# A change to a kernel

A Trainium2 kernel in raw Bass. Each change is traced through the code before it is run; then its result is given, and at the end why.

## The inputs

From the reference program:

~~~python
kernel_name = 'mk_adaln_ffn_d2_seqx_r4_05a06f'
~~~

The reference program's inputs, by name, type and shape:

~~~text
x: float32 [16, 256, 512]
cond_2048: float32 [16, 512]
L0_cond_rms_weight: float32 [512]
L0_cond_Wk: float32 [512, 512]
L0_cond_Wo: float32 [512, 512]
L0_cond_ln_gamma: float32 [512]
L0_cond_ln_beta: float32 [512]
L0_ffn_w_gate: float32 [2048, 512]
L0_ffn_w_up: float32 [2048, 512]
L0_ffn_w_down: float32 [512, 2048]
L1_cond_W_ih: float32 [512, 1536]
L1_cond_W_hh: float32 [512, 1536]
L1_cond_b_ih: float32 [1536]
L1_cond_b_hh: float32 [1536]
L1_ffn_W: float32 [512, 512]
L1_ffn_bias: float32 [512]
L1_ffn_rw1: float32 [64, 512]
L1_ffn_rb1: float32 [64]
L1_ffn_rw2: float32 [32, 64]
L1_ffn_rb2: float32 [32]
L1_ffn_A: float32 [16, 16, 512]
L1_ffn_B: float32 [16, 512, 16]
L1_ffn_gates: float32 [16]
~~~

## The kernel

This version passes the check below. Parts that the changes do not touch are left out, as marked.

~~~python
from contextlib import ExitStack
import concourse.bass as bass
# ... lines 3 to 8 stand in the diff
ACT = mybir.ActivationFunctionType
AX_X = mybir.AxisListType.X
P = 128
B, T, D = 16, 256, 512
STEPS = P // B
TILES = T // STEPS
KD = D // P
FF = 2048
# ... lines 17 to 23 stand in the diff
BLOCKS = P // B
XRING = 8
PIECE = 1024
PIECES = 3 * FF * D // P // PIECE
# ... lines 28 to 33 stand in the diff
            return 0
        if tile >= TILES:
            return TILES * per_tile
    return tile * per_tile + more
def wait(engine, sem, value):
    if not (isinstance(value, int) and value <= 0):
        engine.wait_ge(sem, value)
def wait_apart(engine, passed):
    engine.sem_inc(passed, 1)
def blocked(ap):
    return ap.rearrange("p (n k) -> p n k", k=MXB)
# ... lines 45 to 51 stand in the diff
        def sem(name):
# ... lines 53 to 73 stand in the diff
        rw2_sb = sb("rw2_sb", [HID, EXPERTS])
        minus_half = sb("minus_half", [P, 1])
        xin, xs, xn, xg = sb("xin", [P, D]), sb("xs", [P, D]), sb("xn", [P, D]), sb("xg", [P, D])
# ... lines 77 to 82 left out
        sg, gs, inter = sg_gs[:, 0:D], sg_gs[:, D:2 * D], sb("inter", [P, D])
        fam, fe, fe16, finv = (sb(n, [P, D // MXB]) for n in ("fam", "fe", "fe16", "finv"))
        f8, f8c = sb("f8", [P, D], F8), sb("f8c", [P, D], BF16)
        qf = sb("qf", [P, D], BF16)
# ... lines 87 to 98 stand in the diff
        hid_pre, hid_sg, hid = sb("hid_pre", [P, HID]), sb("hid_sg", [P, HID]), sb("hid", [P, HID])
        hidT = sb("hidT", [HID, P])
        lg0, lg1, lg = (sb(x, [P, EXPERTS]) for x in ("lg0", "lg1", "lg"))
        top, top_at, at_f = sb("top", [P, 8]), sb("top_at", [P, 8], U32), sb("at_f", [P, 8])
        gap, share = sb("gap", [P, 2]), sb("share", [P, 2])
        c0, c1, coeff = (sb(x, [P, EXPERTS]) for x in ("c0", "c1", "coeff"))
# ... lines 105 to 137 stand in the diff
        w_kept_sc = sem("w_scale_kept")
        w_small, w_y, w_m = sem("w_scales"), sem("w_scaled"), sem("w_round")
        w_q, w_out, w_mm, w_ev = sem("w_rounded"), sem("w_quantised"), sem("w_turned"), sem("w_kept")
        c_dve = sem("consts_computed")
# ... lines 142 to 146 left out
        gate_mm, up_mm, sg_done, gs_done, inter_done = (
            sem(x) for x in ("gate_mm", "up_mm", "gate_sigmoid", "gate_silu", "inter_done"))
        f_small, f8_done, f8c_done, qf_done = sem("f_scales"), sem("f8_done"), sem("f8_clipped"), sem("qf_done")
# ... lines 150 to 162 stand in the diff
            sem(x) for x in ("route_mm", "xa_ready", "hid_pre_ready", "hid_sigmoid", "hid_ready",
# ... lines 164 to 166 left out
        passed = sem("passed")
        base_mm, y_mm, y_ok, y_stored = sem("base_mm"), sem("y_mm"), sem("y_ready"), sem("y_stored")
# ... lines 169 to 180 left out
        def count_piece(turn, u, more=0):
# ... lines 182 to 203 left out
        def _(sp):
            def piece(turn, u):
                wait(sp, w_y, count_piece(turn, u, -1))
                wait_apart(sp, passed)
                at = (turn * 2 + u) * P
                src = ffn_w[at:at + P, :] if isinstance(turn, int) else ffn_w[bass.ds(at, P), :]
                sp.dma_start(wst[u][:, :], src).then_inc(w_loaded[u], 16)
            def loads(c):
                Q, F, I, R, L = stages(c)
# ... lines 213 to 222 left out
                if F:
                    wait(sp, x1_done, count(c + 2, 1))
                    wait_apart(sp, passed)
# ... lines 226 to 260 stand in the diff
            def rows(dram, t):
                if isinstance(t, int):
                    return dram[t * P:(t + 1) * P, :]
                return dram[bass.ds(t * P, P), :]
# ... lines 265 to 278 stand in the diff
            for dst, src in first:
                act.dma_start(dst, src).then_inc(first_consts, 16)
            def load_x(p):
# ... lines 282 to 284 left out
                if p == 0:
# ... lines 286 to 295 stand in the diff
                    act.dma_start(wk_sb, WkT).then_inc(wkwo_loaded, 16)
                    act.dma_start(wo_sb, WoT).then_inc(wkwo_loaded, 16)
# ... lines 298 to 300 left out
            def piece(turn, u):
                ps = (ps_gate, ps_up)[u]
# ... lines 303 to 305 left out
            def attention(step):
# ... lines 307 to 321 left out
                nc.scalar.activation(attT[:, :], ps_route[:, :], ACT.Copy).then_inc(at_act, 1)
# ... lines 323 to 338 stand in the diff
                    act.wait_ge(gate_mm, count(f, NF, s + 1))
                    wait(act, gs_done, count(f, NF, s))
                    nc.scalar.activation(sg[:, :], ps_gate[:, :], ACT.Sigmoid).then_inc(sg_done, 1)
# ... lines 342 to 363 left out
            def after(c, s, Q, F, I, L):
# ... lines 365 to 371 left out
                if Q and s == 7:
# ... lines 373 to 375 left out
                    nc.scalar.activation(qxT[:, :, :], turn_b[:, 0:D].rearrange("p (k n) -> p k n", k=KD),
                                         ACT.Copy).then_inc(q_ev, 1)
            def slot(c, s):
                Q, F, I, R, L = stages(c)
# ... lines 380 to 399 stand in the diff
            v = nc.vector
            def scales(turn, u):
                k = count_piece(turn, u) * 4
                dve.wait_ge(w_loaded[u], (turn + 1) * 16)
                v.tensor_reduce(wam[u][:, :], blocked(wst[u][:, :]), AX_X, ALU.max,
                                apply_absolute_value=True).then_inc(w_small, 1)
# ... lines 406 to 413 left out
            def piece(turn, u):
# ... lines 415 to 427 left out
                v.scalar_tensor_tensor(wy[u], wy[u], 4 * ROUND_STEP + 6.0, wm[u], ALU.min, ALU.subtract)\
                    .then_inc(w_q, 1)
            def attention(step):
# ... lines 431 to 439 stand in the diff
                    v.tensor_tensor(sq[:, :], keys, keys, ALU.mult).then_inc(at_dve, 1)
                    v.tensor_tensor(kq[:, :], keys, qw, ALU.mult).then_inc(at_dve, 1)
# ... lines 442 to 456 left out
                if step == 4:
# ... lines 458 to 462 left out
                    v.tensor_tensor(row[2].rearrange("p (n b) -> p n b", b=B), row[1].rearrange("p (n b) -> p n b", b=B),
                                    rowr[:, :].unsqueeze(1).broadcast_to([1, BLOCKS, B]), ALU.mult).then_inc(at_dve, 1)
# ... lines 465 to 492 stand in the diff
                dve.wait_ge(small, k + 1)
                v.tensor_scalar(e[:, :].bitcast(U32), am[:, :].bitcast(U32), EXP_MASK, None,
                                ALU.bitwise_and).then_inc(small, 1)
# ... lines 496 to 501 left out
            def quant_inter(f, s):
                at = count(f, NF, s)
# ... lines 504 to 517 left out
            def others(c, s, Q, F, I, L):
# ... lines 519 to 524 left out
                if L and s == 1:
                    dve.wait_ge(hs_ok, count(l, 1, 1))
                    v.tensor_tensor(hid[:, :], hid_pre[:, :], hid_sg[:, :], ALU.mult).then_inc(hid_ok, 1)
# ... lines 528 to 537 stand in the diff
                    v.tensor_tensor(lg0[:, :], ps_logit, rb2_b[:, :], ALU.add).then_inc(l_small, 1)
                    dve.wait_ge(l_small, k + 1)
                    v.tensor_tensor(lg[:, :], lg0[:, :], gates_b[:, :], ALU.add).then_inc(l_small, 1)
# ... lines 541 to 599 left out
                if L and s == 7:
                    dve.wait_ge(y_mm, count(l, 1, 1))
                    dve.wait_ge(x1b_done, count(l, 1, 1))
                    wait(dve, y_stored, count(l, 16))
                    v.tensor_tensor(y[:, :], ps_base[:, :], x1_bias[:, :], ALU.add).then_inc(y_ok, 1)
            def slot(c, s):
# ... lines 606 to 611 stand in the diff
            scales(0, 0)
            over_pieces(dve, piece, nothing, attention, slot)
            over_tiles(dve, slot)
# ... lines 615 to 629 stand in the diff
                pool.wait_ge(w_small, count_piece(turn, u, 1) * 4)
                g.tensor_tensor(blocked(wy[u]), blocked(wst[u][:, :]), spread(winv[u][:, :]),
                                ALU.mult).then_inc(w_y, 1)
            def piece(turn, u):
# ... lines 634 to 637 left out
                g.tensor_tensor(blocked(wqn[u]), blocked(wy[u]), spread(wsc[u][:, :]), ALU.mult).then_inc(w_out, 1)
            def slot(c, s):
# ... lines 640 to 651 stand in the diff
                        pool.wait_ge(y_mm, count(l, 1, 1))
                    wait_apart(pool, passed)
                    g.tensor_copy(hT_tile[:, :, :], hT_steps[:, :, :, :].rearrange("p k s b -> p k (s b)"))\
                        .then_inc(htile, 1)
                if F and s < NF:
                    at = count(f, NF, s)
# ... lines 658 to 683 left out
                if Q and s == 6:
                    pool.wait_ge(q8c_done, count(q, 1, 1))
                    wait(pool, q_mm, count(q, 1))
                    g.tensor_tensor(blocked(qx[:, :]), blocked(q8c[:, :]), spread(qe16[:, :]),
# ... lines 688 to 695 stand in the diff
            mm, turn_ = nc.tensor.matmul, nc.tensor.transpose
# ... lines 697 to 704 left out
            def piece(turn, u):
                ps = (ps_gate, ps_up)[u]
                wait(pe, w_ev, count_piece(turn, u, -1))
                pe.wait_ge(w_out, count_piece(turn, u, 1))
                for m in range(PIECE // P):
                    last = turn_(ps[:, :].bitcast(BF16)[:, m * P:(m + 1) * P], wqn[u][:, m * P:(m + 1) * P], idb[:, :])
                last.then_inc(w_mm, 1)
            def attention(step):
                if step == 0:
                    pe.wait_ge(at_act, 1)
                    for k in range(KD):
                        last = turn_(ps_route[:, k * P:(k + 1) * P], br[:, k * P:(k + 1) * P], idf[:, :])
# ... lines 717 to 745 left out
            def gate_up(f, n):
# ... lines 747 to 749 left out
                for k in range(KD):
                    last = mm(ps_gate[:, :], qxT[:, k, :], w_ffn(0, n, k), start=k == 0, stop=k == KD - 1)
                last.then_inc(gate_mm, 1)
                wait(pe, inter_done, count(f, NF, n))
                for k in range(KD):
                    last = mm(ps_up[:, :], qxT[:, k, :], w_ffn(8, n, k), start=k == 0, stop=k == KD - 1)
                last.then_inc(up_mm, 1)
            def turn_inter(f, n):
# ... lines 758 to 763 left out
                for k in range(KD):
                    last = turn_(turn_b[:, k * P:(k + 1) * P], qf[:, k * P:(k + 1) * P], idb[:, :])
                last.then_inc(t_mm, 1)
            def down(f, n):
# ... lines 768 to 773 stand in the diff
                last.then_inc(d_mm, 1)
            def turn_x1(f):
                pe.wait_ge(x1_done, count(f, 1, 1))
                pe.wait_ge(t_ev, count(f, NF, NF))
                for k in range(KD):
                    last = turn_(ps_turn[:, k * P:(k + 1) * P], x1[:, k * P:(k + 1) * P], idf[:, :])
                last.then_inc(x_mm, 1)
            def turn_qx(q, F):
                pe.wait_ge(qx_done, count(q, 1, 1))
                wait(pe, q_ev, count(q, 1))
                if F:
                    pe.wait_ge(x_ev, count(q - 1, 1, 1))
# ... lines 786 to 798 stand in the diff
                    pe.wait_ge(htile, count(l, 1, 1))
                    wait(pe, wxaT_ok, count(l, 1))
                for k in ks:
                    last = mm(ps_route[:, 0:ROUTE], hT_tile[:, k, :], wl[:, k, D:D + ROUTE], start=k == 0,
                              stop=k == KD - 1)
                if ks[-1] == KD - 1:
                    last.then_inc(la_mm, 1)
# ... lines 806 to 810 left out
            def logits(l):
                pe.wait_ge(hidT_ok, count(l, 1, 1))
                mm(ps_logit, hidT[:, :], rw2_sb[:, :], start=True, stop=True).then_inc(lg_mm, 1)
            def turn_wxa(l):
                pe.wait_ge(wxa_ok, count(l, 1, 1))
# ... lines 816 to 909 stand in the diff
           L0_ffn_w_gate, L0_ffn_w_up, L0_ffn_w_down, L1_cond_W_ih, L1_cond_W_hh, L1_cond_b_ih, L1_cond_b_hh,
# ... lines 911 to 915 left out
    def arr(a):
        return np.asarray(a)
# ... lines 918 to 928 stand in the diff
         for w in (L0_ffn_w_gate, L0_ffn_w_up)]
        + [arr(L0_ffn_w_down).reshape(KD, P, 2, PIECE).transpose(0, 2, 1, 3).reshape(-1, PIECE)])
    mask = (np.arange(P)[:, None] % B == np.arange(P)[None, :] % B).astype(np.float32)
    pick = np.zeros((P, (2 * BLOCKS - 1) * B), np.float32)
# ... lines 933 to 945 stand in the diff
    nc = bacc.Bacc("TRN2", target_bir_lowering=False, num_devices=1)
    arrays, args = {}, {}
    for name, a in ins.items():
        a = np.ascontiguousarray(a)
# ... lines 950 to 957 stand in the diff
~~~

## The check

Each version is built for the chip and then run in the instruction-level simulator with its race detector on. The run must end, and the outputs must be finite and agree with the reference within bounds. A version can fail by a data race, a semaphore race, a deadlock, NaN or inf, wrong values, a read of memory that it has not written, or a refusal by the build. The simulator fills memory that was never written with NaN and refuses most reads of bytes that still belong to an earlier tile.

## Change 1, to the kernel above

~~~diff
--- before.py
+++ after.py
@@ -3,6 +3,7 @@
 from concourse import mybir
 F32 = mybir.dt.float32
 BF16 = mybir.dt.bfloat16
+F16 = mybir.dt.float16
 F8 = mybir.dt.float8e4
 U32 = mybir.dt.uint32
 ALU = mybir.AluOpType
@@ -17,7 +18,8 @@
 NF = FF // D
 MXB = 32
 GATES = 3 * D
-GW = 3 * P
+HB = KD * B
+GATE_R, GATE_Z, GATE_N = range(3)
 EXPERTS, RANK, HID = 16, 16, 64
 XA = EXPERTS * RANK
 ROUTE = XA + HID
@@ -28,6 +30,8 @@
 EXP_MASK = 0x7F800000
 TINY = 2.0 ** -120
 ROUND_STEP = 1.5 * 2.0 ** 22
+SCALED = 2.0 ** 13
+FILLS = 4
 def count(tile, per_tile, more=0):
     if isinstance(tile, int):
         if tile < 0:
@@ -45,7 +49,7 @@
 def spread(ap):
     return ap.unsqueeze(2).broadcast_to([P, ap.shape[1], MXB])
 def build(nc, x_steps, h0, ident, pick, block_mask, iota, rms_w, query, WkT, WoT, gamma, beta,
-          ffn_w, W_ih, W_hh, b_ih, b_hh, WL, bias, rb1, rw2T, rb2, gates, BT, x1_dram, gi_dram, out):
+          ffn_w, W_ih, W_hh, b_ih, b_hh, WL, bias, rb1, rw2T, rb2, gates, BT, x1_dram, out):
     with ExitStack() as ctx:
         def sb(name, shape, dt=F32):
             return ctx.enter_context(nc.sbuf_tensor(name, shape, dt))
@@ -53,21 +57,22 @@
             return ctx.enter_context(nc.semaphore(name))
         def bank(name):
             return ctx.enter_context(nc.psum_tensor(name, [P, 512], F32))
-        ps_gru, ps_gate, ps_up, ps_down = bank("ps_gru"), bank("ps_gate"), bank("ps_up"), bank("ps_down")
-        ps_gi, ps_base, ps_route, ps_turn = bank("ps_gi"), bank("ps_base"), bank("ps_route"), bank("ps_turn")
-        ps_h = ps_gru[:, GW:GW + P]
+        ps_rn, ps_z, ps_gate, ps_up = bank("ps_rn"), bank("ps_z"), bank("ps_gate"), bank("ps_up")
+        ps_down, ps_gi, ps_route, ps_turn = bank("ps_down"), bank("ps_gi"), bank("ps_route"), bank("ps_turn")
+        ps_base = ps_down
         turn_b = ps_turn[:, :].bitcast(BF16)
         ps_h1T = ps_route[0:HID, ROUTE:ROUTE + P]
         ps_logit = ps_route[:, ROUTE + P:ROUTE + P + EXPERTS]
         wih = sb("wih", [P, KD, GATES])
-        whh = sb("whh", [P, KD, GATES])
+        whh = sb("whh", [P, KD, 2, GATES], F16)
         wq = sb("wq", [P, PIECES, PIECE], BF16)
         wl = sb("wl", [P, KD, D + ROUTE])
         bt = sb("bt", [P, XA // P, D])
         proj = sb("proj", [P, D])
         gamma_b, beta_b, bias_b = sb("gamma_b", [P, D]), sb("beta_b", [P, D]), sb("bias_b", [P, D])
-        bi_b = sb("bi_b", [P, GATES])
-        bhn = sb("bhn", [P, P])
+        b_i, b_h = sb("b_i", [P, 3 * KD]), sb("b_h", [P, 3 * KD])
+        scale = sb("scale", [P, 4])
+        S_W, S_H, S_WH, S_INV = (scale[:, i:i + 1] for i in range(4))
         idf, idb = sb("idf", [P, P]), sb("idb", [P, P], BF16)
         iota_b = sb("iota_b", [P, EXPERTS])
         rb1_b, rb2_b, gates_b = sb("rb1_b", [P, HID]), sb("rb2_b", [P, EXPERTS]), sb("gates_b", [P, EXPERTS])
@@ -87,12 +92,12 @@
         qfT = sb("qfT", [P, NF * KD, P], BF16)
         xres, x1 = sb("xres", [P, D]), sb("x1", [P, D])
         x1T = sb("x1T", [P, KD, P])
-        gi_rows = sb("gi_rows", [P, GATES])
-        gi = sb("gi", [P, STEPS, GW])
-        h, hT = sb("h", [P, P]), sb("hT", [P, P])
-        r_pre, z_pre, hn = sb("r_pre", [P, P]), sb("z_pre", [P, P]), sb("hn", [P, P])
-        r, z, rn, n_pre, n = (sb(x, [P, P]) for x in ("r", "z", "rn", "n_pre", "n"))
-        zc, zh, cn = sb("zc", [P, P]), sb("zh", [P, P]), sb("cn", [P, P])
+        gi = sb("gi", [P, 2 * 3 * STEPS * HB])
+        h = sb("h", [P, HB])
+        hx = sb("hx", [P, KD, 2, B], F16)
+        r_half, r_pre, z_half, z_pre = (sb(x, [P, HB]) for x in ("r_half", "r_pre", "z_half", "z_pre"))
+        hn_half, hn, r, z = (sb(x, [P, HB]) for x in ("hn_half", "hn", "r", "z"))
+        rn, n_pre, n, hmn, zd = (sb(x, [P, HB]) for x in ("rn", "n_pre", "n", "hmn", "zd"))
         hT_steps, hT_tile = sb("hT_steps", [P, KD, STEPS, B]), sb("hT_tile", [P, KD, P])
         x1_in, x1_bias, y = sb("x1_in", [P, D]), sb("x1_bias", [P, D]), sb("y", [P, D])
         xa = sb("xa", [P, ROUTE])
@@ -105,33 +110,38 @@
         wxa = sb("wxa", [P, XA])
         wxaT = sb("wxaT", [P, XA // P, P])
         wst = [sb("wst0", [P, PIECE]), sg_gs[:, 0:PIECE]]
-        gi_flat = gi[:, :, :].rearrange("p s n -> p (s n)")
         qfT_flat = qfT[:, :, :].rearrange("p k n -> p (k n)")
-        wy = [gi_flat[:, u * PIECE:(u + 1) * PIECE] for u in range(2)]
-        wm = [gi_flat[:, 2 * PIECE:3 * PIECE], gi_rows[:, 0:PIECE]]
+        wy = [gi[:, u * PIECE:(u + 1) * PIECE] for u in range(2)]
+        wm = [gi[:, 2 * PIECE:3 * PIECE], sb("wm1", [P, PIECE])[:, :]]
         wqn = [qfT_flat[:, u * PIECE:(u + 1) * PIECE] for u in range(2)]
         wam, we, wnew, wsc, winv = ([sb(f"{x}{u}", [P, PIECE // MXB]) for u in range(2)]
                                     for x in ("wam", "we", "wnew", "wsc", "winv"))
         wih_flat = wih[:, :, :].rearrange("p k n -> p (k n)")
-        whh_flat = whh[:, :, :].rearrange("p k n -> p (k n)")
+        whh_flat = whh[:, :, :, :].rearrange("p k u n -> p (k u n)").bitcast(F32)
         xtile = [wih_flat[:, u * D:(u + 1) * D] for u in range(XRING)]
         wk_sb = wih_flat[:, XRING * D:XRING * D + KD * D].rearrange("p (k n) -> p k n", k=KD)
         wo_sb = whh_flat[:, 0:KD * D].rearrange("p (k n) -> p k n", k=KD)
         br, brT, keys, qw, rw_b, q_b = (whh_flat[:, KD * D + i * D:KD * D + (i + 1) * D] for i in range(6))
-        bhh_rz = whh_flat[:, KD * D + 6 * D:KD * D + 8 * D].rearrange("p (j n) -> p j n", j=KD)
         pick_sb = inter
         sq, kq = xs, xn
         attT = xg
-        maskA, A = r_pre, z_pre
+        maskA, A = sb("maskA", [P, P]), sb("A", [P, P])
         ssq, dot, ms, rinv, score = (sb(x, [P, 1]) for x in ("ssq", "dot", "ms", "rinv", "score"))
-        row = [rn[0:1, :], n_pre[0:1, :], n[0:1, :]]
+        row = [sb(f"row{u}", [1, P])[:, :] for u in range(3)]
         rowm, rows_, rowr = sb("rowm", [1, B]), sb("rows_", [1, B]), sb("rowr", [1, B])
         acol = sb("acol", [P, 1])
+        chunk_max, most = sb("chunk_max", [P, KD]), sb("most", [P, 2])
+        most_all, least, power, inverse = (sb(x, [1, 2]) for x in ("most_all", "least", "power", "inverse"))
+        scale_row, ones_row = sb("scale_row", [1, 4]), sb("ones_row", [1, P])
         first_consts, consts = sem("first_consts_loaded"), sem("consts_loaded")
-        CONSTS = 12 + KD
+        CONSTS = 13
         xt_loaded = [sem(f"xtile_loaded{u}") for u in range(XRING)]
-        wkwo_loaded, wbig_loaded, wl_loaded = sem("wk_wo_loaded"), sem("gru_weights_loaded"), sem("l_weights_loaded")
-        h0_loaded, bhn_loaded, zeroed = sem("h0_loaded"), sem("bhn_loaded"), sem("zeroed")
+        wkwo_loaded, whh_loaded, wih_loaded, wl_loaded = (
+            sem(x) for x in ("wk_wo_loaded", "whh_loaded", "wih_loaded", "l_weights_loaded"))
+        h0_loaded, filled = sem("h0_loaded"), sem("filled")
+        most_dve, most_mm, scale_mm, scale_kept = (
+            sem(x) for x in ("scale_steps", "maxima_in_rows", "scale_spread", "scale_kept"))
+        whh_hi, whh_lo = sem("whh_high_part"), sem("whh_low_part")
         summed = sem("tile_in_block_sums")
         at_pe, at_act, at_dve, at_pool = sem("att_pe"), sem("att_act"), sem("att_dve"), sem("att_pool")
         w_loaded = [sem(f"w_piece_loaded{u}") for u in range(2)]
@@ -150,13 +160,12 @@
         t_mm, t_ev, d_mm = sem("qf_turned"), sem("qfT_ready"), sem("down_mm")
         xres_loaded, x1_done, x1_stored, x_mm, x_ev = (
             sem(x) for x in ("xres_loaded", "x1_done", "x1_stored", "x1_turned", "x1T_ready"))
-        gi_mm, gi_ev, gi_stored = sem("gi_mm"), sem("gi_ready"), sem("gi_stored")
-        gi_loaded = [sem(f"gi_loaded{u}") for u in range(2)]
-        gru_mm, r_pre_ok, z_pre_ok, hn_ok, r_ok, z_ok, rn_ok, n_pre_ok, n_ok = (
-            sem(x) for x in ("gru_mm", "r_pre_ready", "z_pre_ready", "hn_ready", "r_ready", "z_ready",
-                             "rn_ready", "n_pre_ready", "n_ready"))
-        zc_ok, zh_ok, cn_ok, h_ok, h_mm, hT_ok = (
-            sem(x) for x in ("zc_ready", "zh_ready", "cn_ready", "h_ready", "h_turned", "hT_ready"))
+        gi_mm, gi_ev = sem("gi_mm"), sem("gi_ready")
+        rn_mm, z_mm, r_half_ok, z_half_ok, hn_half_ok, r_pre_ok, z_pre_ok, hn_ok = (
+            sem(x) for x in ("rn_mm", "z_mm", "r_half", "z_half", "hn_half", "r_pre_ready", "z_pre_ready", "hn_ready"))
+        r_ok, z_ok, rn_ok, n_pre_ok, n_ok, hmn_ok, zd_ok, h_ok, hx_hi, hx_ok = (
+            sem(x) for x in ("r_ready", "z_ready", "rn_ready", "n_pre_ready", "n_ready", "h_less_n_ready",
+                             "z_times_it_ready", "h_ready", "h_high_part", "h_parts_ready"))
         hcopy, htile = sem("hT_step_copied"), sem("hT_tile_ready")
         x1in_loaded, x1b_done = sem("x1_in_loaded"), sem("x1_bias_ready")
         la_mm, xa_ok, hp_ok, hs_ok, hid_ok, hidT_mm, hidT_ok, lg_mm = (
@@ -226,35 +235,11 @@
                     sp.dma_start(xres[:, :], rows(x_steps, c + 2)).then_inc(xres_loaded, 16)
             def stores(c):
                 Q, F, I, R, L = stages(c)
-                if I:
-                    sp.wait_ge(gi_ev, count(c + 1, 3, 3))
-                    wait_apart(sp, passed)
-                    wait(sp, gi_loaded[0], count(c + 1, 4 * 16))
-                    wait_apart(sp, passed)
-                    wait(sp, gi_loaded[1], count(c + 1, 4 * 16))
-                    wait_apart(sp, passed)
-                    sp.dma_start(gi_dram, gi_rows[:, :]).then_inc(gi_stored, 16)
                 if F:
                     sp.wait_ge(x1_done, count(c + 2, 1, 1))
                     wait_apart(sp, passed)
                     sp.dma_start(rows(x1_dram, c + 2), x1[:, :]).then_inc(x1_stored, 16)
-                if I:
-                    sp.wait_ge(gi_stored, count(c + 1, 16, 16))
-                    wait_apart(sp, passed)
-                    for half in range(2):
-                        if half == 1 and L:
-                            sp.wait_ge(y_ok, count(c - 1, 1, 1))
-                            wait_apart(sp, passed)
-                            sp.dma_start(rows(out, c - 1), y[:, :]).then_inc(y_stored, 16)
-                        wait(sp, h_ok, count(c, STEPS, (half + 1) * STEPS // 2))
-                        wait_apart(sp, passed)
-                        s0 = half * STEPS // 2
-                        for j in range(KD):
-                            sp.dma_start(
-                                gi[32 * j:32 * j + B, s0:s0 + STEPS // 2, :],
-                                gi_dram[s0 * B:s0 * B + P // 2, j * GW:(j + 1) * GW]
-                                .rearrange("(t b) c -> b t c", b=B)).then_inc(gi_loaded[half], 16)
-                elif L:
+                if L:
                     sp.wait_ge(y_ok, count(c - 1, 1, 1))
                     wait_apart(sp, passed)
                     sp.dma_start(rows(out, c - 1), y[:, :]).then_inc(y_stored, 16)
@@ -265,14 +250,16 @@
             def slot(c, s):
                 if s == 0 or (s == 3 and isinstance(c, int) and c == -3):
                     loads(c)
+                if isinstance(c, int) and c == -2 and s == STEPS - 2:
+                    for k in range(KD):
+                        sp.wait_ge(whh_lo, k + 1)
+                        sp.dma_start(wih[:, k, :], W_ih[:, k, :]).then_inc(wih_loaded, 16)
                 if s == STEPS - 1:
                     stores(c)
             over_pieces(sp, piece, nothing, nothing, slot)
-            sp.wait_ge(zeroed, 3)
             over_tiles(sp, slot)
             sp.wait_ge(y_stored, 16 * TILES)
             sp.wait_ge(x1_stored, 16 * TILES)
-            sp.wait_ge(gi_stored, 16 * TILES)
         @block.scalar
         def _(act):
             first = [(idf[:, :], ident), (pick_sb[:, 0:pick.shape[1]], pick)]
@@ -286,10 +273,9 @@
                     small = [(maskA[:, :], block_mask), (rw_b, rms_w.partition_broadcast(P)),
                              (q_b, query.partition_broadcast(P)), (iota_b[:, :], iota.partition_broadcast(P)),
                              (gamma_b[:, :], gamma.partition_broadcast(P)), (beta_b[:, :], beta.partition_broadcast(P)),
-                             (bias_b[:, :], bias.partition_broadcast(P)), (bi_b[:, :], b_ih.partition_broadcast(P)),
+                             (bias_b[:, :], bias.partition_broadcast(P)), (b_i[:, :], b_ih), (b_h[:, :], b_hh),
                              (rb1_b[:, :], rb1.partition_broadcast(P)), (rb2_b[:, :], rb2[0:EXPERTS].partition_broadcast(P)),
                              (gates_b[:, :], gates.partition_broadcast(P)), (rw2_sb[:, :], rw2T)]
-                    small += [(bhh_rz[:, j, :], b_hh[j * GW:j * GW + 2 * P].partition_broadcast(P)) for j in range(KD)]
                     assert len(small) == CONSTS
                     for dst, src in small:
                         act.dma_start(dst, src).then_inc(consts, 16)
@@ -323,16 +309,19 @@
                 act.wait_ge(at_pe, 6)
                 nc.scalar.activation(proj[:, :], ps_base[:, :], ACT.Copy).then_inc(at_act, 1)
                 act.wait_ge(at_act, 7)
-                act.wait_ge(c_dve, 1 + KD)
-                act.dma_start(wih[:, :, :], W_ih).then_inc(wbig_loaded, 16)
-                act.dma_start(whh[:, :, :], W_hh).then_inc(wbig_loaded, 16)
+                for k in range(KD):
+                    act.dma_start(wih[:, k, :], W_hh[:, k, :]).then_inc(whh_loaded, 16)
+                act.dma_start(h[:, :], h0).then_inc(h0_loaded, 16)
                 act.dma_start(wl[:, :, :], WL).then_inc(wl_loaded, 16)
                 act.dma_start(bt[:, :, :], BT).then_inc(wl_loaded, 16)
-                act.wait_ge(zeroed, 2)
-                for j in range(KD):
-                    act.dma_start(h[32 * j:32 * j + B, :], h0[:, j * P:(j + 1) * P]).then_inc(h0_loaded, 16)
-                    act.dma_start(bhn[32 * j:32 * j + 32, :],
-                                  b_hh[j * GW + 2 * P:(j + 1) * GW].partition_broadcast(32)).then_inc(bhn_loaded, 16)
+            def gru_weights(s):
+                if s == 2:
+                    act.wait_ge(scale_mm, 1)
+                    nc.scalar.activation(scale[:, :], ps_route[:, 0:4], ACT.Copy).then_inc(scale_kept, 1)
+                if s == 3:
+                    act.wait_ge(scale_kept, 1)
+                    for k in range(KD):
+                        nc.scalar.activation(whh[:, k, 0, :], wih[:, k, :], ACT.Copy, scale=S_W).then_inc(whh_hi, 1)
             def between(c, s, Q, F, I, L):
                 f, l = c + 2, c - 1
                 if F and s < NF:
@@ -380,20 +369,16 @@
                 if R:
                     t1 = c * STEPS + (s + 1)
                     act.wait_ge(r_pre_ok, t1)
-                    nc.scalar.activation(r[:, :], r_pre[:, :], ACT.Sigmoid).then_inc(r_ok, 1)
+                    nc.scalar.activation(r[:, :], r_pre[:, :], ACT.Sigmoid, scale=S_INV).then_inc(r_ok, 1)
+                    act.wait_ge(n_pre_ok, t1)
+                    nc.scalar.activation(n[:, :], n_pre[:, :], ACT.Tanh, scale=S_INV).then_inc(n_ok, 1)
                     act.wait_ge(z_pre_ok, t1)
-                    nc.scalar.activation(z[:, :], z_pre[:, :], ACT.Sigmoid).then_inc(z_ok, 1)
-                    act.wait_ge(n_pre_ok, t1)
-                    nc.scalar.activation(n[:, :], n_pre[:, :], ACT.Tanh).then_inc(n_ok, 1)
+                    nc.scalar.activation(z[:, :], z_pre[:, :], ACT.Sigmoid, scale=S_INV).then_inc(z_ok, 1)
+                if isinstance(c, int) and c == -2:
+                    gru_weights(s)
                 between(c, s, Q, F, I, L)
-                if R:
-                    act.wait_ge(h_mm, t1 + 1)
-                    wait(act, hcopy, c * STEPS + s)
-                    nc.scalar.activation(hT[:, :], ps_h, ACT.Copy).then_inc(hT_ok, 1)
                 after(c, s, Q, F, I, L)
             over_pieces(act, piece, load_x, attention, slot)
-            act.wait_ge(h_mm, 1)
-            nc.scalar.activation(hT[:, :], ps_h, ACT.Copy).then_inc(hT_ok, 1)
             over_tiles(act, slot)
         @block.vector
         def _(dve):
@@ -431,9 +416,7 @@
                 if step == 0:
                     dve.wait_ge(consts, 16 * CONSTS)
                     v.tensor_tensor(qw, rw_b, q_b, ALU.mult).then_inc(at_dve, 1)
-                    for j in range(KD):
-                        v.tensor_tensor(bi_b[:, j * GW:j * GW + 2 * P], bi_b[:, j * GW:j * GW + 2 * P],
-                                        bhh_rz[:, j, :], ALU.add).then_inc(c_dve, 1)
+                    v.tensor_tensor(b_i[:, 0:2 * KD], b_i[:, 0:2 * KD], b_h[:, 0:2 * KD], ALU.add).then_inc(c_dve, 1)
                 if step == 2:
                     dve.wait_ge(at_act, 3)
                     dve.wait_ge(at_dve, 1)
@@ -465,28 +448,102 @@
                 if step == 5:
                     dve.wait_ge(at_act, 5)
                     v.tensor_scalar(A[:, :], maskA[:, :], acol[:, 0:1], None, ALU.mult).then_inc(at_dve, 1)
+            def gru_weights(s):
+                if s == 0:
+                    for k in range(KD):
+                        dve.wait_ge(whh_loaded, 16 * KD)
+                        v.tensor_reduce(chunk_max[:, k:k + 1], wih[:, k, :], AX_X, ALU.max,
+                                        apply_absolute_value=True).then_inc(most_dve, 1)
+                    dve.wait_ge(most_dve, KD)
+                    v.reduce_max(most[:, 0:1], chunk_max[:, :], AX_X).then_inc(most_dve, 1)
+                    dve.wait_ge(h0_loaded, 16)
+                    v.tensor_reduce(most[:, 1:2], h[:, :], AX_X, ALU.max,
+                                    apply_absolute_value=True).then_inc(most_dve, 1)
+                if s == 1:
+                    dve.wait_ge(most_mm, 1)
+                    v.reduce_max(most_all[:, :], ps_route[0:1, 0:2 * P].rearrange("p (n k) -> p n k", k=P),
+                                 AX_X).then_inc(most_dve, 1)
+                    dve.wait_ge(most_dve, KD + 3)
+                    v.tensor_scalar(power[:, :].bitcast(U32), most_all[:, :].bitcast(U32), EXP_MASK, None,
+                                    ALU.bitwise_and).then_inc(most_dve, 1)
+                    dve.wait_ge(most_dve, KD + 4)
+                    dve.wait_ge(filled, FILLS)
+                    v.tensor_tensor(power[:, :], power[:, :], least[:, :], ALU.max).then_inc(most_dve, 1)
+                    dve.wait_ge(most_dve, KD + 5)
+                    v.reciprocal(inverse[:, :], power[:, :]).then_inc(most_dve, 1)
+                    dve.wait_ge(most_dve, KD + 6)
+                    v.tensor_scalar(scale_row[:, 0:2], inverse[:, :], SCALED, None, ALU.mult).then_inc(most_dve, 1)
+                    dve.wait_ge(most_dve, KD + 7)
+                    v.tensor_tensor(scale_row[:, 2:3], scale_row[:, 0:1], scale_row[:, 1:2],
+                                    ALU.mult).then_inc(most_dve, 1)
+                    dve.wait_ge(most_dve, KD + 8)
+                    v.reciprocal(scale_row[:, 3:4], scale_row[:, 2:3]).then_inc(most_dve, 1)
+                if s == 3:
+                    dve.wait_ge(scale_kept, 1)
+                    dve.wait_ge(c_dve, 2)
+                    v.tensor_scalar(b_i[:, :], b_i[:, :], S_WH, None, ALU.mult).then_inc(c_dve, 1)
+                    v.tensor_scalar(b_h[:, :], b_h[:, :], S_WH, None, ALU.mult).then_inc(c_dve, 1)
+                    high_part()
+                    low_part(1)
+                if s in (3, 4, 5, 6):
+                    k = s - 3
+                    dve.wait_ge(whh_hi, k + 1)
+                    v.scalar_tensor_tensor(whh[:, k, 1, :], wih[:, k, :], S_W, whh[:, k, 0, :], ALU.mult,
+                                           ALU.subtract).then_inc(whh_lo, 1)
+            def by_chunk(ap):
+                return ap.rearrange("p (k b) -> p k b", k=KD)
+            def high_part():
+                v.tensor_scalar(hx[:, :, 0, :], by_chunk(h[:, :]), S_H, None, ALU.mult).then_inc(hx_hi, 1)
+            def low_part(t1):
+                dve.wait_ge(hx_hi, t1)
+                v.scalar_tensor_tensor(hx[:, :, 1, :], by_chunk(h[:, :]), S_H, hx[:, :, 0, :], ALU.mult,
+                                       ALU.subtract).then_inc(hx_ok, 1)
+            def gi_step(c, gate, s, steps=1):
+                at = (gate * STEPS + s) * HB
+                if isinstance(c, int):
+                    at += c % 2 * 3 * STEPS * HB
+                    return gi[:, at:at + steps * HB]
+                return gi[:, bass.ds((c & 1) * (3 * STEPS * HB) + at, steps * HB)]
             def recur(c, s):
                 t1 = c * STEPS + (s + 1)
-                dve.wait_ge(gru_mm, t1)
-                if s % (STEPS // 2) == 0:
-                    dve.wait_ge(gi_loaded[s // (STEPS // 2)], (c + 1) * (16 * KD))
-                v.tensor_tensor(r_pre[:, :], ps_gru[:, 0:P], gi[:, s, 0:P], ALU.add).then_inc(r_pre_ok, 1)
-                v.tensor_tensor(z_pre[:, :], ps_gru[:, P:2 * P], gi[:, s, P:2 * P], ALU.add).then_inc(z_pre_ok, 1)
-                v.tensor_tensor(hn[:, :], ps_gru[:, 2 * P:GW], bhn[:, :], ALU.add).then_inc(hn_ok, 1)
+                high, low = (lambda ps, g: ps[:, g * 2 * HB:(g + 1) * 2 * HB]
+                             .rearrange("p (k u b) -> p k u b", k=KD, u=2)[:, :, u, :] for u in range(2))
+                if s == 0:
+                    dve.wait_ge(gi_ev, count(c, 3, 3))
+                dve.wait_ge(rn_mm, t1)
+                v.tensor_tensor(by_chunk(r_half[:, :]), high(ps_rn, 0), by_chunk(gi_step(c, GATE_R, s)),
+                                ALU.add).then_inc(r_half_ok, 1)
+                v.tensor_tensor(by_chunk(hn_half[:, :]), high(ps_rn, 1),
+                                b_h[:, 2 * KD:3 * KD].unsqueeze(2).broadcast_to([P, KD, B]),
+                                ALU.add).then_inc(hn_half_ok, 1)
+                dve.wait_ge(r_half_ok, t1)
+                v.tensor_tensor(by_chunk(r_pre[:, :]), low(ps_rn, 0), by_chunk(r_half[:, :]),
+                                ALU.add).then_inc(r_pre_ok, 1)
+                dve.wait_ge(hn_half_ok, t1)
+                v.tensor_tensor(by_chunk(hn[:, :]), low(ps_rn, 1), by_chunk(hn_half[:, :]),
+                                ALU.add).then_inc(hn_ok, 1)
                 dve.wait_ge(hn_ok, t1)
                 dve.wait_ge(r_ok, t1)
                 v.tensor_tensor(rn[:, :], r[:, :], hn[:, :], ALU.mult).then_inc(rn_ok, 1)
+                dve.wait_ge(z_mm, t1)
+                v.tensor_tensor(by_chunk(z_half[:, :]), high(ps_z, 0), by_chunk(gi_step(c, GATE_Z, s)),
+                                ALU.add).then_inc(z_half_ok, 1)
                 dve.wait_ge(rn_ok, t1)
-                v.tensor_tensor(n_pre[:, :], rn[:, :], gi[:, s, 2 * P:GW], ALU.add).then_inc(n_pre_ok, 1)
+                v.tensor_tensor(n_pre[:, :], rn[:, :], gi_step(c, GATE_N, s), ALU.add).then_inc(n_pre_ok, 1)
+                dve.wait_ge(z_half_ok, t1)
+                v.tensor_tensor(by_chunk(z_pre[:, :]), low(ps_z, 0), by_chunk(z_half[:, :]),
+                                ALU.add).then_inc(z_pre_ok, 1)
+                dve.wait_ge(n_ok, t1)
+                v.tensor_tensor(hmn[:, :], h[:, :], n[:, :], ALU.subtract).then_inc(hmn_ok, 1)
+                dve.wait_ge(hmn_ok, t1)
                 dve.wait_ge(z_ok, t1)
-                v.tensor_scalar(zc[:, :], z[:, :], -1.0, 1.0, ALU.mult, ALU.add).then_inc(zc_ok, 1)
-                v.tensor_tensor(zh[:, :], z[:, :], h[:, :], ALU.mult).then_inc(zh_ok, 1)
-                dve.wait_ge(zc_ok, t1)
-                dve.wait_ge(n_ok, t1)
-                v.tensor_tensor(cn[:, :], zc[:, :], n[:, :], ALU.mult).then_inc(cn_ok, 1)
-                dve.wait_ge(zh_ok, t1)
-                dve.wait_ge(cn_ok, t1)
-                v.tensor_tensor(h[:, :], cn[:, :], zh[:, :], ALU.add).then_inc(h_ok, 1)
+                v.tensor_tensor(zd[:, :], z[:, :], hmn[:, :], ALU.mult).then_inc(zd_ok, 1)
+                dve.wait_ge(zd_ok, t1)
+                wait(dve, hcopy, c * STEPS + s)
+                v.tensor_tensor(h[:, :], zd[:, :], n[:, :], ALU.add).then_inc(h_ok, 1)
+                dve.wait_ge(h_ok, t1)
+                high_part()
+                low_part(t1 + 1)
             def mx_scales(small, k, src, am, e, e16, inv, used, used_n):
                 v.tensor_reduce(am[:, :], blocked(src[:, :]), AX_X, ALU.max,
                                 apply_absolute_value=True).then_inc(small, 1)
@@ -528,10 +585,11 @@
                 if I and s in (2, 4, 6):
                     g = s // 2 - 1
                     dve.wait_ge(gi_mm, count(i, 3, g + 1))
-                    if g == 0:
-                        wait(dve, gi_stored, count(i, 16))
-                    v.tensor_tensor(gi_rows[:, g * D:(g + 1) * D], ps_gi[:, :], bi_b[:, g * D:(g + 1) * D],
-                                    ALU.add).then_inc(gi_ev, 1)
+                    v.scalar_tensor_tensor(
+                        gi_step(i, g, 0, STEPS).rearrange("p (t k b) -> p t k b", t=STEPS, k=KD),
+                        ps_gi[:, :].rearrange("p (k t b) -> p t k b", k=KD, t=STEPS), S_WH,
+                        b_i[:, g * KD:(g + 1) * KD].unsqueeze(1).unsqueeze(3).broadcast_to([P, STEPS, KD, B]),
+                        ALU.mult, ALU.add).then_inc(gi_ev, 1)
                 if L and s == 3:
                     dve.wait_ge(lg_mm, count(l, 1, 1))
                     k = count(l, 8)
@@ -606,6 +664,8 @@
                 Q, F, I, R, L = stages(c)
                 if R:
                     recur(c, s)
+                if isinstance(c, int) and c == -2:
+                    gru_weights(s)
                 others(c, s, Q, F, I, L)
             dve.wait_ge(first_consts, 32)
             v.tensor_copy(idb[:, :], idf[:, :]).then_inc(c_dve, 1)
@@ -615,15 +675,17 @@
         @block.gpsimd
         def _(pool):
             g = nc.gpsimd
-            g.memset(h[:, :], 0.0).then_inc(zeroed, 1)
-            g.memset(minus_half[:, :], -0.5).then_inc(zeroed, 1)
+            g.memset(minus_half[:, :], -0.5).then_inc(filled, 1)
+            g.memset(ones_row[:, :], 1.0).then_inc(filled, 1)
+            g.memset(least[:, 0:1], 2.0 ** -40).then_inc(filled, 1)
+            g.memset(least[:, 1:2], 1.0).then_inc(filled, 1)
             def attention(step):
                 if step != 2:
                     return
                 pool.wait_ge(at_dve, 4)
                 g.tensor_scalar(ms[:, :], ssq[:, :], 1.0 / D, 1e-6, ALU.mult, ALU.add).then_inc(at_pool, 1)
                 pool.wait_ge(at_pool, 1)
-                pool.wait_ge(zeroed, 2)
+                pool.wait_ge(filled, 1)
                 g.tensor_tensor(rinv[:, :], ms[:, :], minus_half[:, :], ALU.pow).then_inc(at_pool, 1)
             def scale_piece(turn, u):
                 wait(pool, w_out, count_piece(turn, u, -1))
@@ -640,12 +702,12 @@
                 Q, F, I, R, L = stages(c)
                 q, f, l = c + 3, c + 2, c - 1
                 if R:
-                    pool.wait_ge(hT_ok, c * STEPS + (s + 2))
+                    pool.wait_ge(h_ok, c * STEPS + (s + 1))
                     if s == 0:
                         wait(pool, htile, count(c, 1))
                     wait_apart(pool, passed)
-                    g.tensor_copy(hT_steps[:, :, s, :],
-                                  hT[:, :].rearrange("p (k b) -> p k b", k=KD)[:, :, 0:B]).then_inc(hcopy, 1)
+                    g.tensor_copy(hT_steps[:, :, s, :], h[:, :].rearrange("p (k b) -> p k b", k=KD))\
+                        .then_inc(hcopy, 1)
                 if R and s == STEPS - 1:
                     pool.wait_ge(hcopy, c * STEPS + STEPS)
                     if L:
@@ -688,8 +750,6 @@
                                     ALU.mult).then_inc(qx_done, 1)
             scale_piece(0, 0)
             over_pieces(pool, piece, nothing, attention, slot)
-            pool.wait_ge(w_out, PIECES)
-            g.memset(gi[:, :, :], 0.0).then_inc(zeroed, 1)
             over_tiles(pool, slot)
         @block.tensor
         def _(pe):
@@ -768,6 +828,7 @@
                 pe.wait_ge(t_ev, count(f, NF, n + 1))
                 if n == 0:
                     wait(pe, x1_done, count(f, 1))
+                    wait(pe, y_ok, count(f - 3, 1, 1))
                 for k in range(KD):
                     i = n * KD + k
                     last = mm(ps_down[:, :], qfT[:, i, :], w_down(i), start=i == 0, stop=i == NF * KD - 1)
@@ -786,13 +847,15 @@
                 for k in range(KD):
                     last = turn_(turn_b[:, k * P:(k + 1) * P], qx[:, k * P:(k + 1) * P], idb[:, :])
                 last.then_inc(q_mm, 1)
-            def x_wih(i, n, ks):
-                if ks[0] == 0:
+            def x_wih(i, n, js):
+                if js[0] == 0:
                     pe.wait_ge(x_ev, count(i, 1, 1))
                     wait(pe, gi_ev, count(i, 3, n))
-                for k in ks:
-                    last = mm(ps_gi[:, :], x1T[:, k, :], wih[:, k, n * D:(n + 1) * D], start=k == 0, stop=k == KD - 1)
-                if ks[-1] == KD - 1:
+                for j in js:
+                    for k in range(KD):
+                        last = mm(ps_gi[:, j * P:(j + 1) * P], wih[:, k, n * D + j * P:n * D + (j + 1) * P],
+                                  x1T[:, k, :], start=k == 0, stop=k == KD - 1)
+                if js[-1] == KD - 1:
                     last.then_inc(gi_mm, 1)
             def route(l, ks):
                 if ks[0] == 0:
@@ -816,94 +879,91 @@
                 for m in range(XA // P):
                     last = turn_(ps_route[:, m * P:(m + 1) * P], wxa[:, m * P:(m + 1) * P], idf[:, :])
                 last.then_inc(wxa_mm, 1)
-            def base(l, k):
-                if k == 0:
-                    pe.wait_ge(htile, count(l, 1, 1))
-                    wait(pe, y_ok, count(l, 1))
-                mm(ps_base[:, :], hT_tile[:, k, :], wl[:, k, 0:D], start=k == 0, stop=False)
+            def base(l, F):
+                pe.wait_ge(htile, count(l, 1, 1))
+                if F:
+                    pe.wait_ge(x1_done, count(l + 3, 1, 1))
+                wait(pe, y_ok, count(l, 1))
+                for k in range(KD):
+                    mm(ps_base[:, :], hT_tile[:, k, :], wl[:, k, 0:D], start=k == 0, stop=False)
             def experts(l, m):
                 if m == 0:
                     pe.wait_ge(wxaT_ok, count(l, 1, 1))
                 last = mm(ps_base[:, :], wxaT[:, m, :], bt[:, m, :], start=False, stop=m == XA // P - 1)
                 if m == XA // P - 1:
                     last.then_inc(y_mm, 1)
-            def first_part(c, s, Q, F, I, L):
+            x_parts = {1: ((0, (0, 1)),), 2: ((0, (2, 3)),), 3: ((1, (0, 1)),), 4: ((1, (2, 3)),),
+                       5: ((2, (0, 1)),), 6: ((2, (2, 3)),)}
+            def others(c, s, Q, F, I, L):
                 f, i, l = c + 2, c + 1, c - 1
                 if F:
                     if s < NF:
                         gate_up(f, s)
                     if 1 <= s <= NF:
                         turn_inter(f, s - 1)
+                    if s == 4:
+                        down(f, 0)
                     if s == 5:
                         down(f, 1)
+                        down(f, 2)
                     if s == 6:
                         down(f, 3)
-                    if s == 7:
-                        turn_x1(f)
                 if L:
                     if s == 0:
-                        route(l, (0, 1))
-                    if s == 6:
-                        turn_wxa(l)
-                    if s == 7:
-                        base(l, 2)
-                        base(l, 3)
-                        experts(l, 0)
-                if I:
-                    if 1 <= s <= 3:
-                        x_wih(i, (0, 0, 1)[s - 1], ((0,), (2,), (0,))[s - 1])
-                    if s == 4:
-                        x_wih(i, 1, (2, 3))
-                    if s == 5:
-                        x_wih(i, 2, (0, 1))
-                    if s == 6:
-                        x_wih(i, 2, (2, 3))
-            def second_part(c, s, Q, F, I, L):
-                f, i, l = c + 2, c + 1, c - 1
-                if I and 1 <= s <= 3:
-                    x_wih(i, (0, 0, 1)[s - 1], ((1,), (3,), (1,))[s - 1])
-                if F and s == 4:
-                    down(f, 0)
-                if F and s == 5:
-                    down(f, 2)
-                if L:
-                    if s == 0:
-                        route(l, (2, 3))
+                        route(l, range(KD))
                     if s == 2:
                         turn_hid(l)
                     if s == 3:
                         logits(l)
-                    if s == 4:
-                        base(l, 0)
                     if s == 6:
-                        base(l, 1)
-                    if s == 7:
+                        turn_wxa(l)
+                if I:
+                    for n, js in x_parts.get(s, ()):
+                        x_wih(i, n, js)
+                if s == 7:
+                    if F:
+                        turn_x1(f)
+                    if L:
+                        base(l, F)
+                        experts(l, 0)
                         experts(l, 1)
-                if Q and s == 7:
-                    turn_qx(c + 3, F)
+                    if Q:
+                        turn_qx(c + 3, F)
+            def state_products(ps, at, gate):
+                for j in range(KD):
+                    for k in range(KD):
+                        for u in range(2):
+                            last = mm(ps[:, (at + j) * 2 * B:(at + j + 1) * 2 * B],
+                                      whh[:, k, u, gate * D + j * P:gate * D + (j + 1) * P],
+                                      hx[:, k, :, :].rearrange("p u b -> p (u b)"), start=k + u == 0,
+                                      stop=k + u == KD)
+                return last
+            def gru_weights(s):
+                if s == 0:
+                    pe.wait_ge(most_dve, KD + 2)
+                    for i in range(2):
+                        last = mm(ps_route[0:1, i * P:(i + 1) * P], most[:, i:i + 1], idf[:, :], start=True, stop=True)
+                    last.then_inc(most_mm, 1)
+                if s == 1:
+                    pe.wait_ge(most_dve, KD + 9)
+                    pe.wait_ge(filled, FILLS)
+                    mm(ps_route[:, 0:4], ones_row[:, :], scale_row[:, :], start=True, stop=True).then_inc(scale_mm, 1)
             def slot(c, s):
                 Q, F, I, R, L = stages(c)
                 if R:
-                    t1 = c * STEPS + (s + 1)
-                    pe.wait_ge(hT_ok, t1)
-                    for k in range(KD):
-                        for j in range(KD):
-                            last = mm(ps_gru[32 * j:32 * j + 32, 0:GW], hT[:, 32 * k:32 * k + 32],
-                                      whh[:, k, j * GW:(j + 1) * GW], start=k == 0, stop=k == KD - 1,
-                                      tile_position=(0, 32 * j))
-                    last.then_inc(gru_mm, 1)
-                first_part(c, s, Q, F, I, L)
-                if R:
-                    pe.wait_ge(h_ok, t1)
-                    turn_(ps_h, h[:, :], idf[:, :]).then_inc(h_mm, 1)
-                second_part(c, s, Q, F, I, L)
+                    pe.wait_ge(hx_ok, c * STEPS + (s + 1))
+                    state_products(ps_rn, 0, GATE_R)
+                    state_products(ps_rn, KD, GATE_N).then_inc(rn_mm, 1)
+                    state_products(ps_z, 0, GATE_Z).then_inc(z_mm, 1)
+                if isinstance(c, int):
+                    if c == -2:
+                        gru_weights(s)
+                    if c == -1 and s == 1:
+                        pe.wait_ge(wih_loaded, 16 * KD)
+                others(c, s, Q, F, I, L)
             pe.wait_ge(c_dve, 1)
             over_pieces(pe, piece, block_sums, attention, slot)
-            pe.wait_ge(h0_loaded, 16 * KD)
-            pe.wait_ge(bhn_loaded, 16 * KD)
-            turn_(ps_h, h[:, :], idf[:, :]).then_inc(h_mm, 1)
             pe.wait_ge(w_ev, PIECES)
-            pe.wait_ge(wbig_loaded, 32)
             pe.wait_ge(wl_loaded, 32)
             over_tiles(pe, slot)
 def kernel(x, cond_2048, L0_cond_rms_weight, L0_cond_Wk, L0_cond_Wo, L0_cond_ln_gamma, L0_cond_ln_beta,
@@ -918,11 +978,8 @@
     def chunks(w):
         w = arr(w)
         return w.reshape(w.shape[0] // P, P, w.shape[1]).transpose(1, 0, 2)
-    def by_unit_chunk(w):
-        w = arr(w)
-        lead = w.shape[:-1]
-        w = w.reshape(*lead, 3, KD, P)
-        return np.swapaxes(w, -3, -2).reshape(*lead, GATES)
+    def on_partitions(w):
+        return arr(w).reshape(-1, P).T
     x = arr(x)
     ffn = np.concatenate(
         [arr(w).reshape(FF // 256, 2, P, KD, P).transpose(0, 2, 3, 1, 4).reshape(-1, PIECE)
@@ -933,13 +990,13 @@
     pick[np.arange(P), (BLOCKS - 1) * B + np.arange(P) % B] = 1
     ins = dict(
         x_steps=x.transpose(1, 0, 2).reshape(T * B, D),
-        h0=arr(cond_2048), ident=np.eye(P, dtype=np.float32), pick=pick, block_mask=mask,
+        h0=chunks(arr(cond_2048).T).reshape(P, HB), ident=np.eye(P, dtype=np.float32), pick=pick, block_mask=mask,
         iota=np.arange(EXPERTS, dtype=np.float32),
         rms_w=arr(L0_cond_rms_weight), query=arr(cond_2048)[1],
         WkT=chunks(arr(L0_cond_Wk).T), WoT=chunks(arr(L0_cond_Wo).T),
         gamma=arr(L0_cond_ln_gamma), beta=arr(L0_cond_ln_beta), ffn_w=ffn,
-        W_ih=chunks(by_unit_chunk(L1_cond_W_ih)), W_hh=chunks(by_unit_chunk(L1_cond_W_hh)),
-        b_ih=by_unit_chunk(L1_cond_b_ih), b_hh=by_unit_chunk(L1_cond_b_hh),
+        W_ih=chunks(L1_cond_W_ih), W_hh=chunks(L1_cond_W_hh),
+        b_ih=on_partitions(L1_cond_b_ih), b_hh=on_partitions(L1_cond_b_hh),
         WL=chunks(np.concatenate([arr(L1_ffn_W), arr(L1_ffn_A).reshape(XA, D), arr(L1_ffn_rw1)]).T),
         bias=arr(L1_ffn_bias), rb1=arr(L1_ffn_rb1), rw2T=arr(L1_ffn_rw2)[:EXPERTS].T, rb2=arr(L1_ffn_rb2),
         gates=arr(L1_ffn_gates), BT=chunks(arr(L1_ffn_B).transpose(0, 2, 1).reshape(XA, D)))
@@ -950,8 +1007,7 @@
         arrays[f"in_{name}"] = a
         args[name] = nc.dram_tensor(f"in_{name}", a.shape, mybir.dt.from_np(a.dtype), kind="ExternalInput").ap()
     x1_dram = nc.dram_tensor("x1_dram", (T * B, D), F32, kind="Internal").ap()
-    gi_dram = nc.dram_tensor("gi_dram", (P, GATES), F32, kind="Internal").ap()
     out = nc.dram_tensor("out_rows", (T * B, D), F32, kind="ExternalOutput").ap()
-    build(nc, **args, x1_dram=x1_dram, gi_dram=gi_dram, out=out)
+    build(nc, **args, x1_dram=x1_dram, out=out)
     res = run_bass_kernel_spmd(nc, [arrays], core_ids=[0])
     return np.ascontiguousarray(res.results[0]["out_rows"].reshape(T, B, D).transpose(1, 0, 2))
~~~

### Trace

1. Hunks in order.
 - F16, `HB`=64, gate indices, `SCALED`, `FILLS`=4; `GW` goes.
 - `gi_dram` goes. Banks become `ps_rn`, `ps_z`, `ps_gate`, `ps_up`, `ps_down`, `ps_gi`, `ps_route`, `ps_turn`, with `ps_base = ps_down`.
 - `whh` is F16 in two parts; `b_i`, `b_h`, `scale` appear.
 - `gi` becomes [P, 3072]; `h` is [P,64]; `hx` holds two fp16 parts; the gate temporaries are new.
 - Aliases: `wm[1]`, `maskA`, `A` and `row` get their own buffers.
 - Semaphores for loading, scaling and the recurrence are replaced.
 - SP: gi stores and reloads go; `W_ih` loads at c=-2, s=6.
 - ACT: constants, `W_hh` loaded into `wih`, scale copy, high weight part, gates with `S_INV`; hT copies go.
 - DVE: scale computation, low parts, new `recur`, gi written straight to SBUF.
 - Pool: fills, hcopy from `h`; gi memset goes.
 - PE: `down` gets a `y_ok` wait, `x_wih` is transposed, `base`, `others`, `state_products` and `gru_weights` are new.
 - Host: layouts of h0, W and the biases.

2. Sizes and aliases. Does `whh_flat` still fit its users? Old `whh`: 4·1536·4 = 24576 bytes; new: 4·2·1536·2 = 24576 bytes, or 6144 fp32. Aliases end at 2048+6·512 = 5120. `gi` has 2·3·8·64 = 3072 columns, and `wy[0]`, `wy[1]`, `wm[0]` take 3·1024 = 3072. The dropped `gi_rows` (6144 bytes) outweighs `wm1` (4096). Closed.

3. Constants. `small` has maskA, rw_b, q_b, iota, gamma, beta, bias, b_i, b_h, rb1, rb2, gates, rw2: 13, and `CONSTS = 13`. Closed by the assert.

4. Scale chain. `most_dve` gets 4 chunk maxima, then two reductions (6 = KD+2); PE waits KD+2 and posts `most_mm`. DVE then goes to KD+3 and, in order, mask, max, reciprocal, SCALED, product, reciprocal: KD+9. PE waits KD+9 and `filled`=4, then posts `scale_mm`; ACT waits it at s=2, and `scale_kept` gates s=3 on both engines. No cycle. fp16 range: for the weights the power of two is at most the maximum and more than half of it, and for h `least` also keeps it at 1 or more, so scaled values stay below 2^14. Closed.

5. Weight reload. Could `W_ih` overwrite `wih` while parts are still read? `whh_lo` k+1 follows DVE's read of chunk k, and that read waits `whh_hi` k+1, posted by ACT's read. SP waits `whh_lo, k + 1`; PE waits `wih_loaded, 16 * KD` before the first `x_wih` at c=-1, s=1. Closed.

6. Biases. The scaling increments `c_dve` to 3 and 4, and no wait on 4 follows. `low_part(1)` waits `hx_hi` ≥ 1, posted by a later DVE instruction on a strict FIFO queue, and the first bias reads are one tile later. An intervening DVE op plus a semaphore lies between, which is what the Trainium skill's VectorE page on DRAIN measured as removing the stale read.

7. PSUM groups. In `state_products`, start holds at k=u=0 and stop at k+u=4, only k=3,u=1. Each j group occupies 32 columns and finishes before the next starts. A later start clears only bits, as the skill's PSUM page says, so earlier sums keep their data. R uses columns 0–127 of `ps_rn`, N 128–255. PE rewrites them only after `hx_ok`, posted behind DVE's reads. Closed.

8. `hx` and `h` overwrite. DVE waits `rn_mm` and `z_mm` at t1 before `high_part`, so PE has read `hx`. Pool reads `h` for hcopy; DVE waits `hcopy` ≥ c·8+s before rewriting it, so the previous copy is done. Closed.

9. `high, low = (lambda ps, g: ... [:, :, u, :] for u in range(2))`. Which u does each lambda read? Both close over the one generator variable. Unpacking exhausts the generator, leaving u=1. Both lambdas are called later, so both select u=1. Then `r_half` = low + gi and `r_pre` = low + r_half; the high product W·h_hi is never read. The low part is the fp16 rounding remainder of h, so the recurrent contribution is almost absent. That gives finite wrong values, if the run reaches its end.

10. The shared bank `ps_base = ps_down`. `base(l, F)` waits `x1_done, count(l + 3, 1, 1)`: l+3 = f, so DVE has emptied down's sum first. It also waits `y_ok, count(l, 1)`. That side is satisfiable: `down(f, 3)` was issued at s=6.

11. The other side: in `down`, at n==0, `wait(pe, y_ok, count(f - 3, 1, 1))`. Which y does this ask for? In `others`, `f, i, l = c + 2, c + 1, c - 1`, so f-3 = l. It asks for y_ok ≥ l+1, the y of this very tile's l.
 - c=-2: f=0, f-3=-3, count 0, no wait. c=-1: f-3=-2, none. c=0: f-3=-1, none.
 - c=1: f=3, f-3=0, count(0,1,1) = 1, and `wait` passes it on as `wait_ge(y_ok, 1)`. PE reaches it at s=4 through `down(f, 0)`.

12. Who raises y_ok to 1? Only DVE's `if L and s == 7`, after `dve.wait_ge(y_mm, count(l, 1, 1))` = 1. `y_mm` comes from `experts(l, 1)`, called in PE's `if s == 7` branch. For l=0, L is true first at c=1, since SP's `rows(out, c - 1)` and `htile`, posted at c=0, s=7, agree. So PE at c=1, s=4 waits on an increment that depends on PE's own c=1, s=7 matmul. Could y of l=0 arise in tile 0? There l=-1, and `htile` reaches 1 only at the end of that tile. No.

13. Could an unseen part of `count` rescue it? The printed part ends with `return tile * per_tile + more`, and 0 lies between the negative guard and `TILES`=32. At a middle trip, c=10: down waits y_ok ≥ 10, while 9 have been posted by s=4. Same off-by-one throughout. PE instructions wait in issue order, so nothing behind s=4 runs; DVE then stops at `gi_mm`, and pool, ACT and SP stop behind those.

14. Remaining operands. The gi write has three free dimensions (t,k,b), with only one PSUM tensor input. Pool reads `h` in SBUF, not PSUM. No refusal shows in these lines. The `h0` layout [P, k·16+b] matches `by_chunk`.

15. Weighing. Two faults stand. The late-bound `u` gives wrong values visible only when outputs are compared. The `y_ok` wait blocks PE in tile c=1 on every schedule, well before the 32 tiles end, so the comparison is never reached. No data race or refusal was found ahead of it. The forecast is a deadlock at `down(3, 0)`.

Verdict before the run: it deadlocks (chance of passing: 2 in 100).

### Result

The version was refused by the build.

~~~text
AssertionError: scalar_tensor_tensor: in0 lowers to [[512, 128], [16, 8], [128, 4], [1, 16]], which has 3 free dimensions of more than one element; the compiler back end takes at most two besides the partition dimension (contiguous dimensions merge: slice or rearrange the operand so that they do, or issue one scalar_tensor_tensor per outer index) (the compiler back end: "ScalarTensorTensor instruction requires 2D or 3D inputs")
  line 184, in over_tiles: all_slots(c)
  line 182, in all_slots: slot(c, s)
  line 669, in slot: others(c, s, Q, F, I, L)
  line 588, in others: v.scalar_tensor_tensor(
~~~

## Trying a fix

The message names `in0` of the `scalar_tensor_tensor` in `others`: `[[512, 128], [16, 8], [128, 4], [1, 16]]`. The 512 by 128 is the partition dimension. `ps_gi` is stored `(k t b)` but read as `t k b`, so t steps 16, k steps 128 and b steps 1; none merge, leaving three free dimensions where two are allowed. The added `gi_ev` write set this off; step 14 counted the dimensions without seeing the limit. One instruction per unit chunk leaves t and b. Each chunk's bias is then one column, so `tensor_scalar` suffices. Each part posts its own increment, making `gi_ev` 12 per tile. No other printed `scalar_tensor_tensor` exceeds two. Steps 9 and 11 hold and need mending too; the in-place bias scaling also gets a wait of its own.

~~~diff
--- before.py
+++ after.py
@@ -484,4 +484,5 @@
                     v.tensor_scalar(b_i[:, :], b_i[:, :], S_WH, None, ALU.mult).then_inc(c_dve, 1)
                     v.tensor_scalar(b_h[:, :], b_h[:, :], S_WH, None, ALU.mult).then_inc(c_dve, 1)
+                    dve.wait_ge(c_dve, 4)
                     high_part()
                     low_part(1)
@@ -507,8 +508,8 @@
             def recur(c, s):
                 t1 = c * STEPS + (s + 1)
-                high, low = (lambda ps, g: ps[:, g * 2 * HB:(g + 1) * 2 * HB]
+                high, low = (lambda ps, g, u=u: ps[:, g * 2 * HB:(g + 1) * 2 * HB]
                              .rearrange("p (k u b) -> p k u b", k=KD, u=2)[:, :, u, :] for u in range(2))
                 if s == 0:
-                    dve.wait_ge(gi_ev, count(c, 3, 3))
+                    dve.wait_ge(gi_ev, count(c, 3 * KD, 3 * KD))
                 dve.wait_ge(rn_mm, t1)
                 v.tensor_tensor(by_chunk(r_half[:, :]), high(ps_rn, 0), by_chunk(gi_step(c, GATE_R, s)),
@@ -586,9 +587,9 @@
                     g = s // 2 - 1
                     dve.wait_ge(gi_mm, count(i, 3, g + 1))
-                    v.scalar_tensor_tensor(
-                        gi_step(i, g, 0, STEPS).rearrange("p (t k b) -> p t k b", t=STEPS, k=KD),
-                        ps_gi[:, :].rearrange("p (k t b) -> p t k b", k=KD, t=STEPS), S_WH,
-                        b_i[:, g * KD:(g + 1) * KD].unsqueeze(1).unsqueeze(3).broadcast_to([P, STEPS, KD, B]),
-                        ALU.mult, ALU.add).then_inc(gi_ev, 1)
+                    for j in range(KD):
+                        v.tensor_scalar(
+                            gi_step(i, g, 0, STEPS).rearrange("p (t k b) -> p t k b", t=STEPS, k=KD)[:, :, j, :],
+                            ps_gi[:, j * P:(j + 1) * P].rearrange("p (t b) -> p t b", b=B), S_WH,
+                            b_i[:, g * KD + j:g * KD + j + 1], ALU.mult, ALU.add).then_inc(gi_ev, 1)
                 if L and s == 3:
                     dve.wait_ge(lg_mm, count(l, 1, 1))
@@ -829,5 +830,5 @@
                 if n == 0:
                     wait(pe, x1_done, count(f, 1))
-                    wait(pe, y_ok, count(f - 3, 1, 1))
+                    wait(pe, y_ok, count(f - 3, 1))
                 for k in range(KD):
                     i = n * KD + k
@@ -851,5 +852,5 @@
                 if js[0] == 0:
                     pe.wait_ge(x_ev, count(i, 1, 1))
-                    wait(pe, gi_ev, count(i, 3, n))
+                    wait(pe, gi_ev, count(i, 3 * KD, n * KD))
                 for j in js:
                     for k in range(KD):
~~~

Each of the four parts reads 128 adjacent columns and writes 8 steps of 16, within the limit. Both printed waits on `gi_ev` follow the new count of 12. `down` now asks for the y of the tile before, posted one tile earlier, and `high` selects its own half. The main risks are a wait on `gi_ev` in left-out lines, the register-held offset with `c & 1`, and operand rules that the refusal hid. Chance of passing: 66 in 100.

The patched version passed the check.

The run confirms a build within the operand limit and outputs within bounds in the simulator; the patched version was not run on a chip. The patch cures the fault for the check and keeps the direct write of `gi`, giving up the single instruction per gate. No run tested the `gi_ev` count of 12, `u=u` or the `y_ok` hunk alone. Another place to mend is the column order of `gi`.

## Why change 1 failed

The rule, which comes from the message, allows an input of this instruction two free dimensions of more than one element. Two neighbours merge only if the outer step equals the inner step times the inner count. Before the change a `tensor_tensor` took `ps_gi[:, :]` and contiguous 512-column slices of `gi_rows` and `bi_b`, and the reordering was left to the DMAs through `gi_dram`, so no operand of that instruction was permuted. The first run settles nothing beyond this refusal.

On a chip. The build refuses this version, so no program exists and nothing reaches a chip.

The trace in hindsight. Step 14 went wrong. It wrote "The gi write has three free dimensions (t,k,b), with only one PSUM tensor input", then "No refusal shows in these lines". It counted the dimensions and checked only the PSUM input limit, never the instruction's own dimension limit. The written view of `gi` is contiguous and merges to one free dimension. The permuted `ps_gi` keeps three, and so does the broadcast `b_i`, whose steps are 0, 1 and 0.

Step 15 ranked a deadlock first, although a build refusal precedes any run. The deadlock of steps 11 to 13 and the late-bound `u` of step 9 were never reached in the failing version. By the printed code both are real faults behind the refusal. The patched version mends both, with `count(f - 3, 1)` and `u=u`, and it passed; no run showed either fault alone. Step 11's c=1 arithmetic holds.

To carry over. When a change adds a `scalar_tensor_tensor` with a permuted or broadcast view, write each input's [step, count] pairs, merge the contiguous ones, and check that at most two free dimensions remain, before looking for scheduling faults.
